# A change to a kernel

A Trainium2 kernel in raw Bass. Each change is traced through the code before it is run; then its result is given, and at the end why.

## The inputs

From the reference program:

~~~python
kernel_name = 'mk_cond_resid_d1_seqx_r2_324d77'
_drawn_inputs = setup_inputs
def setup_inputs(seed: int=0):
    np.random.seed(seed)
    _w = jnp.asarray
    def _rec_inputs():
        import jax
        import jax.numpy as jnp
        _rk = jax.random.key(seed)
        x = 7.22e-05 + 1 * jax.random.normal(jax.random.fold_in(_rk, 1), (16, 512, 1024), jnp.float32)
        _lenS = 512 - jax.random.randint(jax.random.fold_in(_rk, 7), (16,), 0, max(1, 512 // 4) + 1, jnp.int32)
        _lenS2 = 512 - jax.random.randint(jax.random.fold_in(_rk, 8), (16,), 0, max(1, 512 // 4) + 1, jnp.int32)
        cond_2048 = jax.random.bernoulli(jax.random.fold_in(_rk, 11), 0.5063, (16, 1024)).astype(jnp.float32)
        return (x, cond_2048)
    x, cond_2048 = _rec_inputs()
    def _L0_cond_setup():
        import jax, jax.numpy as jnp
        import numpy as np
        NH = 8
        NEG = -1e+30
        key = jax.random.key(seed)
        k1, k2, k3, k4 = jax.random.split(key, 4)
        B, D, T = (4, 512, 1024)
        x = jax.random.normal(k1, (B, D, T), dtype=jnp.float32)
        mask = jax.random.randint(k2, (B, T), 0, 2).astype(jnp.float32)
        lim = float(np.sqrt(6.0 / (D + D)))
        Wq = jax.random.uniform(k3, (D, D), dtype=jnp.float32, minval=-lim, maxval=lim)
        Wo = jax.random.uniform(k4, (D, D), dtype=jnp.float32, minval=-lim, maxval=lim)
        return {'x': x, 'mask': mask, 'Wq': Wq, 'Wo': Wo}
    _L0_cond_all = _L0_cond_setup()
    _L0_cond_in = {k: v for k, v in _L0_cond_all.items() if k in ('Wq', 'Wo')}
    del _L0_cond_all
    return {'x': x, 'cond_2048': cond_2048, 'L0_cond_Wq': _L0_cond_in['Wq'], 'L0_cond_Wo': _L0_cond_in['Wo']}
def setup_inputs(seed=0):
    import zlib
    import numpy as np
    out = dict(_drawn_inputs(seed))
    spreads = {}
    factors = {}
    for name, (base, spread) in spreads.items():
        noise = np.random.default_rng([zlib.crc32(name.encode()), seed]).standard_normal(out[name].shape)
        drawn = base * np.exp(spread * noise) if base else spread * noise
        out[name] = jnp.asarray(drawn.astype(out[name].dtype))
    for name, factor in factors.items():
        out[name] = (out[name] * factor).astype(out[name].dtype)
    return out
~~~

## The kernel

This version passes the check below. Parts that the changes do not touch are left out, as marked.

~~~python
from contextlib import ExitStack
import concourse.bass as bass
from concourse import mybir
P = 128
F32 = mybir.dt.float32
F32R = mybir.dt.float32r
BF16 = mybir.dt.bfloat16
F16 = mybir.dt.float16
I32 = mybir.dt.int32
ALU = mybir.AluOpType
ACT = mybir.ActivationFunctionType
AX = mybir.AxisListType
HEADS = 8
DK = 64
PAIRS = HEADS // 2
NEG = -1e30
SLOTS = 4
OPA, OPB, OPY, OPX = range(4)
PROJ_AT = [(0, 3), (1, 3), (2, 3), (4, 2), (4, 3), (5, 3), (6, 3), (7, 3)]
V_AT = (0, 1)
XT_AT = [(3, 1), (3, 2), (3, 3), (3, 4), (4, 0)]
OUT_AT = [(1, 2), (1, 4), (2, 0), (2, 2), (2, 3)]
XBAR_AT, W_AT = (7, 1), (7, 3)
RECIPROCAL_AT = [(2, 1), (2, 1), (3, 0), (3, 1)]
SCALE_AT = [(4, 1), (0, 0)]
CTX_LOW_AT = (2, 0)
MASKS_AT, MASKED_AT = (2, 4, 1), (3, 0)
SUM_AT = [(4, 0, 1), (4, 1, 0), (4, 1, 1), (5, 1, 0), (5, 1, 1), (5, 2, 1), (6, 1, 0), (6, 1, 1), (6, 2, 0)]
ADD_W_FROM, SCATTER_TAIL_FROM, GATHER_TAIL_FROM = 0, 5, 17
class Form:
    def __init__(self, name, NT, R, T, NP, NA, split):
        self.name, self.NT, self.R, self.T = name, NT, R, T
        self.C = NT * R
        self.H = self.C // 2
        self.NTALL = -(-T // R)
        self.RL = T - R * (self.NTALL - 1)
        self.NTAIL = self.NTALL - NT
        self.NP, self.NA = NP, NA
        self.split = split
    def rows(self, k):
        return self.RL if k == self.NTALL - 1 else self.R
def misc_jobs(form, has_prev, has_next):
    NT = form.NT
    table = {(h, k): [] for h in range(HEADS) for k in range(NT)}
    steps = list(table)
    for h in range(HEADS):
        if h % 2 == 1 and (h < 7 or has_next):
            table[h, V_AT[0]].append(("V", ((h + 1) // 2, 0)))
            table[h, V_AT[1]].append(("V", ((h + 1) // 2, 1)))
        if h > 0 or has_prev:
            table[h, 2].append(("L", h - 1))
    if has_prev:
        for k, at in enumerate(out_steps(form)):
            table[at].append(("out", k))
    for at, pair in zip(PROJ_AT, ((2, 1), (3, 0), (3, 1), (4, 0), (4, 1), (5, 0), (5, 1), (6, 0))):
        if at < (4, 0) or has_next:
            table[at].append(("proj", pair))
    if has_next:
        for k in range(NT):
            table[XT_AT[k] if form.split else (3, k)].append(("xT", k))
        table[XBAR_AT].append(("xbar", 0))
        table[W_AT].append(("w", 0))
    for h in range(HEADS - 1 + has_next):
        table[h, 0].append(("mT", h + 1))
    for jobs in table.values():
        assert all(name not in TWO_PARTS for name, _ in jobs[:-2])
    return table
TWO_PARTS = ("proj", "out", "w")
LATE = ("proj", "out", "w", "xT")
def out_steps(form):
    return OUT_AT if form.NT == 5 else \
        [(0, 5), (0, 5), (0, 6), (0, 6), (0, 7), (0, 7), (1, 1), (1, 3)]
def pool_jobs(form, has_prev, has_next):
    NT, NTAIL = form.NT, form.NTAIL
    table = {(h, k): [] for h in range(HEADS) for k in range(NT)}
    steps = list(table)
    scatters = [steps[steps.index(at) + (1 if form.split else 2)] for at in out_steps(form)]
    gathers = [max(steps[steps.index(at) + 2], (1, 4)) for at in scatters]
    for i in range(NTAIL):
        table[steps[ADD_W_FROM + i]].append(("add_w", i))
        table[steps[SCATTER_TAIL_FROM + i]].append(("scatter_tail", i))
    if has_prev:
        for i, at in enumerate(scatters):
            table[at].append(("scatter", i))
    if has_next:
        for i in range(NTAIL):
            table[steps[GATHER_TAIL_FROM + i]].append(("gather", NT + i))
        for i in range(NT):
            table[gathers[i]].append(("gather", i))
    return table
def masked_from(form):
    return MASKED_AT if form.split else (2, 4)
def vector_jobs(form, has_prev, has_next):
    table = {(h, k, a): [] for h in range(HEADS) for k in range(form.NT) for a in range(2)}
    for h in range(HEADS):
        if h > 0 or has_prev:
            for quarter, at in enumerate(RECIPROCAL_AT if form.split else [(2, 1), (3, 0), (3, 1), (4, 0)]):
                table[(h, *at)].append(("reciprocal", quarter))
            table[(h, *SCALE_AT[0]) if form.split else (h, 4, 1)].append(("scale", 0))
            if not form.split:
                table[h, 4, 1].append(("scale", 1))
        if form.split and (h > 1 or has_prev):
            table[(h, *SCALE_AT[1])].append(("scale", 1))
            if h % 2:
                table[(h, *CTX_LOW_AT)].append(("ctx_low", 0))
    if has_next:
        table[MASKS_AT if form.split else (2, 3, 1)].append(("masks", 0))
        steps = SUM_AT
        for i in range(1, form.NTALL):
            table[steps[i - 1]].append(("sum_tokens", i))
    return table
def front_jobs(form):
    return ([("xT", k, -1) for k in range(form.NT)] + [("proj", (0, 0), 0), ("proj", (0, 1), 0)]
            + [("V", (0, 0), 0), ("V", (0, 1), 0), ("proj", (1, 0), 0), ("proj", (1, 1), 0)]
            + [("proj", (2, 0), 0), ("mT", 0, 0), ("xbar", 0, -1), ("w", 0, -1)])
def tail_jobs(form):
    return [("L", -1, 0)] + [("out", k, 0) for k in range(form.NT)]
def with_banks(form):
    def give(jobs, start, two_back):
        out = []
        for i, (name, arg, back) in enumerate(jobs):
            out.append((name, arg, (start + i) % 2, two_back[-2]))
            two_back = [two_back[-1], (name, arg, back)]
        return out, two_back
    def give_table(table, start, two_back):
        steps = list(table)
        flat, two_back = give([(*job, 0) for at in steps for job in table[at]], start, two_back)
        flat = iter(flat)
        return {at: [next(flat) for _ in table[at]] for at in steps}, two_back
    def one_later(two_back):
        return [(name, arg, back - 1) for name, arg, back in two_back]
    def count(table):
        return sum(map(len, table.values()))
# ... lines 134 to 136 left out
    at = len(front)
# ... lines 138 to 143 left out
    return front, first, mid, last, tail
def at_least(eng, sem, value):
    if not isinstance(value, int) or value > 0:
        eng.wait_ge(sem, value)
def wait_alone(eng, sem, value, passed):
    if not isinstance(value, int) or value > 0:
        eng.wait_ge(sem, value)
        eng.sem_inc(passed, 1)
def attention_kernel(nc, x_rows, mask_t, wq, wqT, woT, out_rows, B, T, D):
    KD = D // P
    TT = T // P
    forms = [Form("small", 5, 108, T, 4, 2, True), Form("middle", 5, 116, T, 4, 2, True),
             Form("full", 8, 128, T, 2, 1, False)]
    SCALE = float(DK) ** -0.5
    with ExitStack() as ctx:
        def sb(name, shape, dt, stack=ctx):
            return stack.enter_context(nc.sbuf_tensor(name, shape, dt))
        def psum(name, shape, dt):
            return ctx.enter_context(nc.psum_tensor(name, shape, dt))
        def sem(name):
            return ctx.enter_context(nc.semaphore(name))
        ST = [psum(f"scores{i}", [P, 512], F32) for i in range(3)]
        MX = [psum(f"max_scores{i}", [P, 512], F32) for i in range(2)]
        CT = psum("ctx_psum", [P, 512], F32)
        MB = [psum(f"misc{i}", [P, 512], F32) for i in range(2)]
        G = sb("G", [P, KD, D], F32)
        ident = sb("ident", [P, P], F32)
        identR = sb("identR", [P, P], F32R)
        ones64 = sb("ones64", [P, DK], F32)
# ... lines 173 to 178 left out
        tokid = sb("tokid", [P, TT, B], F32)
        sems = {n: sem(n) for n in (
            "loaded mask_loaded consts_made iotas_made consts_cast mask_cast counted pos_step pos_done g_made g_kept "
            "place_step onehots_made perm_made idx_made jidx_made ops_cleared").split()}
        loaded, mask_loaded, consts_made, iotas_made, consts_cast, mask_cast, counted, pos_step, pos_done, g_made, \
            g_kept, place_step, onehots_made, perm_made, idx_made, jidx_made, ops_cleared = sems.values()
        s_ready, mx_ready, pv_done = sem("s_ready"), sem("mx_ready"), sem("pv_done")
        xT_ready, xbar_ready, w_ready = sem("xT_ready"), sem("xbar_ready"), sem("w_ready")
        proj_ready, v_ready, mT_ready = sem("proj_ready"), sem("v_ready"), sem("mT_ready")
        l_ready, out_ready = sem("l_ready"), sem("out_ready")
        exp_done, xT_kept, hi_done, v_kept = sem("exp_done"), sem("xT_kept"), sem("hi_done"), sem("v_kept")
        xbar_kept, w_kept, ct_kept, q_kept = sem("xbar_kept"), sem("w_kept"), sem("ct_kept"), sem("q_kept")
        whi_done, ctx_hi_done = sem("whi_done"), sem("ctx_hi_done")
        mx_red, mcol_done, mrow_done, lo_done = sem("mx_red"), sem("mcol_done"), sem("mrow_done"), sem("lo_done")
        ctx_done, xv_done, xsum_step, mask_step = sem("ctx_done"), sem("xv_done"), sem("xsum_step"), sem("mask_step")
        out_step, out_done, rsum_done = sem("out_step"), sem("out_done"), sem("rsum_done")
        recip_step, xlo_done, ctx_lo_done = sem("recip_step"), sem("xlo_done"), sem("ctx_lo_done")
        wlo_done = sem("wlo_done")
        pacc_step, idx_copied, tail_added = sem("pacc_step"), sem("idx_copied"), sem("tail_added")
        sp_passed, pool_passed = sem("sp_passed"), sem("pool_passed")
        dup = [sem(f"dup{i}") for i in range(SLOTS)]
        mrow_put = [sem(f"mrow_put{i}") for i in range(2)]
        gathered = [sem(f"gathered{i}") for i in range(TT)]
        scattered = [sem(f"scattered{i}") for i in range(TT)]
        gathered_tail = sem("gathered_tail")
        scattered_tail = [sem(f"scattered_tail{i}") for i in range(2)]
        start = ExitStack()
        mask_f = sb("mask_f", [P, TT, B], F32, start)
        mask_b = sb("mask_b", [P, TT, B], BF16, start)
        tri = sb("tri", [P, P], BF16, start)
        ones_b = sb("ones_b", [P, P], BF16, start)
        cnt = sb("cnt", [P, TT, B], F32, start)
        behind = sb("behind", [P, TT, B], F32, start)
# ... lines 212 to 214 left out
        for f, t in zip(forms, tensors):
            own = ExitStack()
            def keep(name, shape, dt, stack=own, t=t, f=f):
                t[name] = sb(f"{f.name}_{name}", shape, dt, stack)
# ... lines 219 to 240 left out
            keep("ops", [P, SLOTS, 4, f.C], F32R)
            keep("H", [P, 2, f.C], F32R)
            keep("L", [P, 2, f.C], F32R)
            if f.split:
                keep("Q", [P, 2, f.C], F32)
            keep("V", [P, 2, f.NT, P], F32)
            keep("Pt", [P, f.NP, 2, f.H], F32)
            keep("Pacc", [P, f.NA, 2, f.H], F32)
            keep("ctxraw", [P, f.H], F32)
            keep("rsum", [P, f.H], F32)
            keep("w", [P, 2, D], F32)
            keep("xbarT", [P, KD, P], F32)
            keep("xsum", [P, D], F32)
            keep("xv", [P, f.NA, D], F32)
            keep("mxp", [P, 2, f.NT, 2], F32)
            keep("mcol", [P, 2, f.NT], F32)
            keep("mrow", [f.NT, 2, f.R], F32R)
            if f.split:
                for name in ("wqT_hi", "wqT_lo", "woT_hi", "woT_lo"):
                    keep(name, [P, KD, D], F32R)
                keep("xcT_lo", [P, KD, f.C], F32R)
                keep("ctx", [P, 2, f.C], F32)
                keep("ctxT", [P, KD, f.C], F32R)
                keep("ctxT_lo", [P, KD, f.C], F32R)
            else:
                over = ExitStack()
                sb("under_wq", [P, KD, f.C - D], F32, over)
                wq_sb = sb("wq_sb", [P, KD, D], F32, over)
                over.close()
                keep("ctxT", [P, KD, f.C], F32)
                wqT_sb = sb("wqT_sb", [P, KD, D], F32, own)
# ... lines 272 to 275 left out
        def run_batches(eng, form, plan, batch, tail):
            front, first, mid, last, tail_plan = plan
            batch(0, 0, first, False, True)
            batch(1, 1, mid, True, True)
            with eng.Fori(2, B - 2, 2) as b:
                batch(b, 0, mid, True, True)
                batch(b + 1, 1, mid, True, True)
            batch(B - 2, 0, mid, True, True)
            batch(B - 1, 1, last, True, False)
            tail(tail_plan)
        def fitting_form(eng, body):
            eng.wait_ge(pos_done, 2)
            n = eng.value_load(n_max_i[0:1, 0:1], min_val=0, max_val=T)
            with eng.If(n <= forms[0].C):
                body(forms[0], tensors[0], plans[0])
            with eng.Else():
                with eng.If(n <= forms[1].C):
                    body(forms[1], tensors[1], plans[1])
                with eng.Else():
                    body(forms[2], tensors[2], plans[2])
        @block.sync
        def _(sp):
# ... lines 298 to 300 left out
            def body(f, t, plan):
                NT, R = f.NT, f.R
                def copy_operands(s, h):
                    slot, r0, stage = h % SLOTS, DK * (h % 2), (h // 2) % 2
                    hi = t["H"][r0:r0 + DK, stage, :]
                    lo = t["L"][r0:r0 + DK, stage, :]
                    wait_alone(sp, lo_done, s - h % 2 + 2, sp_passed)
                    wait_alone(sp, s_ready, 2 * NT * (s - SLOTS + 1), sp_passed)
                    for op, half, src in ((OPA, 0, hi), (OPA, 1, lo), (OPB, 0, hi), (OPB, 1, hi), (OPY, 0, hi),
                                          (OPX, 0, lo)):
                        sp.dma_start(t["ops"][DK * half:DK * half + DK, slot, op, :].bitcast(F32),
                                     src.bitcast(F32)).then_inc(dup[slot], 16)
                def put_max_row(s, h):
                    wait_alone(sp, mrow_done, s + 1, sp_passed)
                    sp.dma_start(t["ops"][DK:DK + 1, h % SLOTS, OPX, :].bitcast(F32).rearrange("o (k r) -> o k r", r=R),
                                 t["mrow"][:, h % 2, :].bitcast(F32)).then_inc(mrow_put[h % 2], 16)
# ... lines 317 to 321 left out
                def batch(b, par, table, has_prev, has_next):
                    for h in range(HEADS):
                        s = HEADS * b + h
                        if h < HEADS - 1 or has_next:
                            put_max_row(s + 1, h + 1)
                        if h < HEADS - 3 or has_next:
                            copy_operands(s + 3, h + 3)
# ... lines 329 to 331 left out
        def _(pool):
            nc.gpsimd.memset(ident[:], 0.0).then_inc(consts_made, 1)
            nc.gpsimd.memset(tri[:], 1.0).then_inc(consts_made, 1)
            nc.gpsimd.memset(ones_b[:], 1.0).then_inc(consts_made, 1)
            nc.gpsimd.memset(ones64[:], 1.0).then_inc(consts_made, 1)
            nc.gpsimd.memset(meanT[:], 1.0 / T).then_inc(consts_made, 1)
            nc.gpsimd.memset(tiny[:], 1e-30).then_inc(consts_made, 1)
            pool.wait_ge(consts_made, 6)
            nc.gpsimd.affine_select(out=ident[:], in_=ident[:], compare_op=ALU.not_equal, fill=1.0, base=0,
                                    pattern=[[-1, P]], channel_multiplier=1).then_inc(consts_made, 1)
            nc.gpsimd.affine_select(out=tri[:], in_=tri[:], compare_op=ALU.is_ge, fill=0.0, base=0,
                                    pattern=[[1, P]], channel_multiplier=-1).then_inc(consts_made, 1)
            nc.gpsimd.iota(tokid_i[:], pattern=[[P, TT], [0, B]], base=0, channel_multiplier=1).then_inc(iotas_made, 1)
            def body(f, t, plan):
                NT, R, NTALL, NTAIL = f.NT, f.R, f.NTALL, f.NTAIL
                nc.gpsimd.iota(t["tileno_i"][:], pattern=[[1, NTALL]], base=0, channel_multiplier=0).then_inc(iotas_made, 1)
                nc.gpsimd.iota(t["rowno_i"][:], pattern=[[1, R]], base=0, channel_multiplier=0).then_inc(iotas_made, 1)
                nc.gpsimd.iota(t["jidx_i"][:], pattern=[[R, NTALL]], base=0, channel_multiplier=1).then_inc(iotas_made, 1)
                nc.gpsimd.iota(t["boff_i"][:], pattern=[[T, B], [0, NTALL]], base=0, channel_multiplier=0).then_inc(iotas_made, 1)
                def copy_order(b, par, k):
                    copies = NT + (1 if NTAIL else 0)
                    if k == NT:
                        at_least(pool, scattered_tail[par], 8 * NTAIL * (b - par))
                        nc.gpsimd.tensor_copy(t["idx_cur"][:R, par, NT:], t["idx"][:R, b, NT:]).then_inc(idx_copied, 1)
                        wait_alone(pool, idx_copied, copies * b + NT + 1, pool_passed)
                    if k < NT:
                        at_least(pool, scattered[k], 16 * (b - 1))
                        nc.gpsimd.tensor_copy(t["idx_cur"][:R, par, k:k + 1],
                                              t["idx"][:R, b, k:k + 1]).then_inc(idx_copied, 1)
                        wait_alone(pool, idx_copied, copies * b + k + 1, pool_passed)
                def gather(b, par, k):
                    r = f.rows(k)
                    nc.gpsimd.indirect_dma_start(
                        out=t["xg"][:r, par, k, :], out_offset=None, in_=x_rows,
                        in_offset=bass.IndirectOffsetOnAxis(ap=t["idx_cur"][:r, par, k:k + 1], axis=0),
                    ).then_inc(gathered[k] if k < NT else gathered_tail, 16)
                def scatter(par, k, done):
                    r = f.rows(k)
                    nc.gpsimd.indirect_dma_start(
                        out=out_rows, in_=t["xg"][:r, par, k, :], in_offset=None,
                        out_offset=bass.IndirectOffsetOnAxis(ap=t["idx_cur"][:r, par, k:k + 1], axis=0),
                    ).then_inc(done, 16)
                def add_w(b, par, i):
                    if i == 0:
                        at_least(pool, w_kept, b + 1)
                        at_least(pool, xsum_step, (NTALL - 1) * (b + 1))
                    r, xk = f.rows(NT + i), t["xg"][:, par, NT + i, :]
                    nc.gpsimd.tensor_tensor(xk[:r], xk[:r], t["w"][:r, par, :], ALU.add).then_inc(tail_added, 1)
                def scatter_tail(b, par, i):
                    if i == 0:
                        wait_alone(pool, tail_added, NTAIL * (b + 1), pool_passed)
                    scatter(par, NT + i, scattered_tail[par])
                def job(name, arg, b, par):
                    if name == "scatter":
                        wait_alone(pool, out_done, NT * (b - 1) + arg + 1, pool_passed)
                        scatter(1 - par, arg, scattered[arg])
                    elif name == "gather":
                        if arg <= NT:
                            copy_order(b + 1, 1 - par, arg)
                        gather(b + 1, 1 - par, arg)
                    elif name == "add_w":
                        add_w(b, par, arg)
                    elif name == "scatter_tail":
                        scatter_tail(b, par, arg)
                def add_tile(s, h, k):
                    acc, p0 = t["Pacc"][:R, h % f.NA], (NT * h + k) % f.NP
                    if k == 1:
                        at_least(pool, l_ready, s - f.NA + 1)
                        other = t["Pt"][:R, (NT * h) % f.NP]
                    else:
                        pool.wait_ge(pacc_step, (NT - 1) * s + k - 1)
                        other = acc
                    pool.wait_ge(exp_done, 2 * (NT * s + k) + 2)
                    nc.gpsimd.tensor_tensor(acc, other, t["Pt"][:R, p0], ALU.add).then_inc(pacc_step, 1)
                pool.wait_ge(idx_made, 1)
                for k in range(NTALL):
                    if k <= NT:
                        copy_order(0, 0, k)
                    gather(0, 0, k)
                if f.split:
                    for i, (w, name) in enumerate(((wqT_sb, "wqT"), (woT_sb, "woT"))):
                        pool.wait_ge(whi_done, i + 1)
                        nc.gpsimd.tensor_tensor(t[name + "_lo"][:], w[:], t[name + "_hi"][:].bitcast(F32),
                                                ALU.subtract).then_inc(wlo_done, 1)
                pool.wait_ge(idx_made, 2)
                if f.split:
                    pool.wait_ge(wlo_done, 2)
                nc.gpsimd.memset(t["ops"][DK:P, :, OPX, :].bitcast(F32), 0.0).then_inc(ops_cleared, 1)
                nc.gpsimd.memset(t["ops"][DK:P, :, OPY, :].bitcast(F32), 0.0).then_inc(ops_cleared, 1)
                pool.wait_ge(ops_cleared, 2)
                nc.gpsimd.memset(t["ops"][DK:DK + 1, :, OPY, :].bitcast(F32), 1.0).then_inc(ops_cleared, 1)
                def batch(b, par, table, has_prev, has_next):
                    jobs = pool_jobs(f, has_prev, has_next)
                    for h in range(HEADS):
                        for k in range(NT):
                            if k > 0:
                                add_tile(HEADS * b + h, h, k)
                            for name, arg in jobs[h, k]:
                                job(name, arg, b, par)
                def tail(jobs):
                    for i in range(NT):
                        pool.wait_ge(out_done, NT * (B - 1) + i + 1)
                        scatter((B - 1) % 2, i, scattered[i])
                    for i in range(NT):
                        pool.wait_ge(scattered[i], 16 * B)
                    for par in range(2):
                        at_least(pool, scattered_tail[par], 8 * NTAIL * B)
                run_batches(pool, f, plan, batch, tail)
            fitting_form(pool, body)
        @block.scalar
        def _(act):
            act.wait_ge(consts_made, 8)
            def body(f, t, plan):
                NT, R, C, H = f.NT, f.R, f.C, f.H
# ... lines 446 to 452 left out
                def job(name, arg, bank, b, par):
                    if name == "xT":
                        act.wait_ge(xT_ready, NT * (b + 1) + arg + 1)
                        at_least(act, proj_ready, 2 * PAIRS * (b + 1))
                        nc.scalar.copy(t["xcT"][:, :, R * arg:R * arg + R],
                                       MB[bank][:, 0:KD * R].rearrange("p (c r) -> p c r", c=KD)).then_inc(xT_kept, 1)
                        if arg + 1 < NT:
                            zero_masked(b + 1, 1 - par, arg + 1)
                    elif name == "xbar":
                        act.wait_ge(xbar_ready, b + 2)
                        at_least(act, w_ready, b + 1)
                        nc.scalar.copy(t["xbarT"][:].rearrange("p k n -> p (k n)"), MB[bank][:, 0:KD * P]).then_inc(xbar_kept, 1)
                    elif name == "w":
                        act.wait_ge(w_ready, b + 2)
                        at_least(act, out_done, NT * b)
                        at_least(act, tail_added, f.NTAIL * b)
                        nc.scalar.copy(t["w"][:, 1 - par, :], MB[bank][:, 0:D]).then_inc(w_kept, 1)
                    elif name == "proj":
                        g, half = arg
                        p = PAIRS * b + g
                        act.wait_ge(proj_ready, 2 * p + half + 1)
                        at_least(act, lo_done, 2 * p - 2)
                        at_least(act, dup[(2 * g) % SLOTS], 96 * (2 * b + g // 2))
                        at_least(act, dup[(2 * g + 1) % SLOTS], 96 * (2 * b + g // 2))
                        at_least(act, v_ready, 2 * p - 2)
                        cols = slice(half * H, half * H + H)
                        q = MB[bank][:, 0:H]
                        if f.split:
                            nc.scalar.copy(t["Q"][:, g % 2, cols], q).then_inc(q_kept, 1)
                            act.wait_ge(q_kept, 2 * p + half + 1)
                            q = t["Q"][:, g % 2, cols]
                        nc.scalar.copy(t["H"][:, g % 2, cols], q).then_inc(hi_done, 1)
                    elif name == "V":
                        g, part = arg
                        p = PAIRS * b + g
                        n = min(4, NT - 4 * part)
                        act.wait_ge(v_ready, 2 * p + part + 1)
                        at_least(act, pv_done, NT * (2 * p - 2))
                        nc.scalar.copy(t["V"][:R, g % 2, 4 * part:4 * part + n, :],
                                       MB[bank][:R, 0:n * P].rearrange("r (k c) -> r k c", k=n)).then_inc(v_kept, 1)
                def keep_sums(s, bank):
                    act.wait_ge(l_ready, s + 1)
                    at_least(act, ctx_done, s)
                    nc.scalar.activation(t["rsum"][:], MB[bank][:, 0:H], ACT.Identity,
                                         bias=tiny[:, 0:1]).then_inc(rsum_done, 1)
                def max_row(h, b, s, bank):
                    act.wait_ge(mT_ready, s + 1)
                    at_least(act, mrow_put[h % 2], 16 * ((HEADS // 2) * b + h // 2))
                    nc.scalar.copy(t["mrow"][:, h % 2, :], MB[bank][:NT, 0:R]).then_inc(mrow_done, 1)
                def keep_ctx(s, h):
                    act.wait_ge(pv_done, NT * (s + 1))
                    at_least(act, ctx_done, s)
                    nc.scalar.copy(t["ctxraw"][:], CT[:, 0:H]).then_inc(ct_kept, 1)
                def ctx_high(b, pair):
                    act.wait_ge(ctx_done, HEADS * b + 2 * pair + 2)
                    at_least(act, out_ready, NT * b)
                    nc.scalar.copy(t["ctxT"][:, pair, :], t["ctx"][:, pair % 2, :]).then_inc(ctx_hi_done, 1)
                def zero_masked(b, par, k):
                    act.wait_ge(gathered[k], 16 * (b + 1))
                    if k == 0:
                        act.wait_ge(mask_step, 3 * (b + 1))
                    at_least(act, xT_ready, NT * b + k + 1 - f.NA)
                    nc.scalar.mul(t["xv"][:R, k % f.NA, :], t["xg"][:R, par, k, :],
                                  t["valid"][:R, par, k:k + 1]).then_inc(xv_done, 1)
# ... lines 517 to 556 left out
                def tail(jobs):
                    keep_ctx(HEADS * B - 1, HEADS - 1)
                    keep_sums(HEADS * B - 1, jobs[0][2])
                    if f.split:
                        ctx_high(B - 1, PAIRS - 1)
# ... lines 562 to 564 left out
        def _(dve):
# ... lines 566 to 569 left out
            dve.wait_ge(consts_made, 8)
            nc.vector.tensor_copy(identR[:], ident[:]).then_inc(consts_cast, 1)
            dve.wait_ge(counted, 1)
            nc.vector.tensor_copy(cnt[:].rearrange("p t b -> p (t b)"), ST[0][:, 0:TT * B]).then_inc(pos_step, 1)
            nc.vector.tensor_copy(n_all[:], ST[1][:, 0:B]).then_inc(pos_step, 1)
            dve.wait_ge(pos_step, 3)
            nc.vector.tensor_tensor(behind[:], tokid[:], cnt[:], ALU.subtract).then_inc(pos_step, 1)
            nc.vector.tensor_reduce(n_max[:], n_all[:], AX.X, ALU.max).then_inc(pos_step, 1)
            dve.wait_ge(pos_step, 5)
            nc.vector.tensor_tensor(behind[:], behind[:], n_all[:].unsqueeze(1).to_broadcast([P, TT, B]),
# ... lines 580 to 588 left out
            def body(f, t, plan):
                NT, R, C, H, NTALL = f.NT, f.R, f.C, f.H, f.NTALL
# ... lines 591 to 626 left out
                def masks(b, par):
                    n = n_all[:, bass.ds(b, 1)]
                    j = t["jidx"][:, 0:NT]
                    at_least(dve, exp_done, 2 * NT * HEADS * (b - 1))
                    at_least(dve, out_done, NT * (b - 1))
                    nc.vector.tensor_scalar(t["valid"][:, par, :], j, n, None, ALU.is_lt).then_inc(mask_step, 1)
                    nc.vector.tensor_scalar(t["inv"][:, par, :], j, n, None, ALU.is_ge).then_inc(mask_step, 1)
                    nc.vector.tensor_scalar(t["kbias"][:, par, :], j, n, NEG, ALU.is_ge, ALU.mult).then_inc(mask_step, 1)
                    dve.wait_ge(mask_step, 3 * (b + 1))
# ... lines 636 to 640 left out
                        at_least(dve, xbar_ready, b)
                        other = t["xg"][:R, par, 0, :]
                    else:
                        dve.wait_ge(xsum_step, (NTALL - 1) * b + k - 1)
                        other = acc[:r]
                    if k == NT:
                        at_least(dve, gathered_tail, 16 * f.NTAIL * (b + 1))
                    nc.vector.tensor_tensor(acc[:r], other, t["xg"][:r, par, k, :], ALU.add).then_inc(xsum_step, 1)
                def reduce_max(s, h, m):
                    dve.wait_ge(mx_ready, 2 * NT * s + m + 1)
                    nc.vector.tensor_reduce(t["mxp"][:R, h % 2, m // 2, m % 2:m % 2 + 1], MX[m % 2][:R, 0:H], AX.X,
                                            ALU.max).then_inc(mx_red, 1)
                    if m == 2 * NT - 1:
                        dve.wait_ge(mx_red, 2 * NT * (s + 1))
                        at_least(dve, mT_ready, s - 1)
                        nc.vector.tensor_reduce(t["mcol"][:R, h % 2, :], t["mxp"][:R, h % 2], AX.X, ALU.max,
                                                negate=True).then_inc(mcol_done, 1)
                def job(name, arg, bank, b, par, s):
                    if name == "proj":
                        g, half = arg
                        p = PAIRS * b + g
                        dve.wait_ge(hi_done, 2 * p + half + 1)
                        cols = slice(half * H, half * H + H)
                        q = t["Q"][:, g % 2, cols] if f.split else MB[bank][:, 0:H]
                        nc.vector.tensor_tensor(t["L"][:, g % 2, cols], q,
                                                t["H"][:, g % 2, cols].bitcast(F32), ALU.subtract).then_inc(lo_done, 1)
                    elif name == "out":
                        finish_tile(b - 1, 1 - par, arg, bank)
                    elif name == "xT" and f.split:
                        dve.wait_ge(xT_kept, NT * (b + 1) + arg + 1)
                        cols = slice(R * arg, R * arg + R)
                        nc.vector.tensor_tensor(t["xcT_lo"][:, :, cols],
                                                MB[bank][:, 0:KD * R].rearrange("p (c r) -> p c r", c=KD),
                                                t["xcT"][:, :, cols].bitcast(F32), ALU.subtract).then_inc(xlo_done, 1)
                def reciprocal(s, quarter):
                    dve.wait_ge(rsum_done, s + 1)
                    cols = slice(H * quarter // 4, H * (quarter + 1) // 4)
                    nc.vector.reciprocal(t["rsum"][:, cols], t["rsum"][:, cols]).then_inc(recip_step, 1)
                def ctx_low(b, pair):
                    dve.wait_ge(ctx_hi_done, PAIRS * b + pair + 1)
                    nc.vector.tensor_tensor(t["ctxT_lo"][:, pair, :], t["ctx"][:, pair % 2, :],
                                            t["ctxT"][:, pair, :].bitcast(F32), ALU.subtract).then_inc(ctx_lo_done, 1)
# ... lines 683 to 713 left out
                def finish_tile(b, par, k, bank):
                    xk = t["xg"][:R, par, k, :]
                    dve.wait_ge(out_ready, NT * b + k + 1)
                    dve.wait_ge(w_kept, b + 1)
                    at_least(dve, out_done, NT * b + k)
                    nc.vector.scalar_tensor_tensor(out=t["xsum"][:R], in0=MB[bank][:R, 0:D],
                                                   scalar=t["valid"][:R, par, k:k + 1], in1=xk, op0=ALU.mult,
                                                   op1=ALU.add).then_inc(out_step, 1)
                    dve.wait_ge(out_step, NT * b + k + 1)
                    nc.vector.scalar_tensor_tensor(out=xk, in0=t["w"][:R, par, :], scalar=t["inv"][:R, par, k:k + 1],
                                                   in1=t["xsum"][:R], op0=ALU.mult, op1=ALU.add).then_inc(out_done, 1)
# ... lines 725 to 759 left out
                def tail(jobs):
                    if f.split:
                        alone("scale", 1, B, B % 2, -2)
                    for name, arg, bank, before in jobs:
                        job(name, arg, bank, B, B % 2, HEADS * B - 1)
                        if name == "L":
                            for quarter in range(4):
                                alone("reciprocal", quarter, B, B % 2, -1)
                            for half in range(2):
                                alone("scale", half, B, B % 2, -1)
                            if f.split:
                                alone("ctx_low", 0, B, B % 2, -1)
# ... lines 772 to 774 left out
        def _(pe):
# ... lines 776 to 784 left out
            def body(f, t, plan):
                NT, R, C, H, NTALL = f.NT, f.R, f.C, f.H, f.NTALL
                def order(b, bank, col):
                    for tt in range(TT):
                        last = nc.tensor.matmul(bank[:R, col], t["hot_row"][:, tt, b, :], t["hot_tile"][:, tt, b, :],
                                                start=(tt == 0), stop=(tt == TT - 1))
                    last.then_inc(perm_made, 1)
# ... lines 792 to 806 left out
                def tile_cols(i):
                    return slice(R * i, R * i + R)
                def half_cols(i):
                    return slice(H * i, H * i + H)
                def pair_cols(i):
                    return slice(P * i, P * i + P)
                def max_scores(s, s4, h, m):
                    ops = t["ops"][:, h % SLOTS]
                    if m == 0:
                        pe.wait_ge(dup[h % SLOTS], 96 * (s4 + 1))
                    at_least(pe, mx_red, 2 * NT * s + m - 1)
                    nc.tensor.matmul(MX[m % 2][:R, 0:H], ops[:, OPA, tile_cols(m // 2)], ops[:, OPB, half_cols(m % 2)],
                                     start=True, stop=True).then_inc(mx_ready, 1)
# ... lines 820 to 834 left out
                def times_values(s, p, h, k):
                    if k == 0:
                        at_least(pe, ct_kept, s)
                        at_least(pe, v_kept, 2 * p + 2)
                    for half in range(2):
                        pe.wait_ge(exp_done, 2 * (NT * s + k) + half + 1)
                        last = nc.tensor.matmul(CT[DK * half:DK * half + DK, 0:H],
                                                t["V"][:R, (h // 2) % 2, k, DK * (h % 2):DK * (h % 2) + DK],
                                                t["Pt"][:R, (NT * h + k) % f.NP, half, :],
                                                start=(k == 0), stop=(k == NT - 1))
                    last.then_inc(pv_done, 1)
                def bank_left(name, arg, b):
# ... lines 847 to 854 left out
                    elif name == "V":
                        at_least(pe, v_kept, 2 * (PAIRS * b + arg[0]) + arg[1] + 1)
                    elif name == "mT":
                        at_least(pe, mrow_done, HEADS * b + arg + 1)
                    elif name == "L":
# ... lines 860 to 862 left out
                def product(out, left, left_whole, left_at, right, right_whole, right_at, c):
                    if not f.split:
                        return nc.tensor.matmul(out, left_whole[left_at], right_whole[right_at],
                                                start=(c == 0), stop=(c == KD - 1))
                    lefts = [t[n] for n in ((left + "_hi", left + "_lo") if left == "wqT" else (left, left + "_lo"))]
                    rights = [t[n] for n in ((right + "_hi", right + "_lo") if right == "woT" else (right, right + "_lo"))]
                    for i, (a, z) in enumerate(((0, 0), (0, 1), (1, 0))):
                        last = nc.tensor.matmul(out, lefts[a][left_at], rights[z][right_at],
                                                start=(c == 0 and i == 0), stop=(c == KD - 1 and i == 2))
                    return last
                def job(name, arg, bank, before, b, par, s, chunks=range(KD)):
                    mb = MB[bank]
                    if before and chunks[0] == 0:
                        bank_left(before[0], before[1], b + before[2])
                    if name == "xT":
                        pe.wait_ge(xv_done, NT * (b + 1) + arg + 1)
                        for c in range(KD):
                            last = nc.tensor.transpose(mb[:, R * c:R * c + R], t["xv"][:R, arg % f.NA, P * c:P * c + P],
                                                       ident[:R, :R])
                        last.then_inc(xT_ready, 1)
                    elif name == "xbar":
                        pe.wait_ge(xsum_step, (NTALL - 1) * (b + 2))
                        for c in range(KD):
                            last = nc.tensor.matmul(mb[:, P * c:P * c + P], t["xsum"][:R, P * c:P * c + P], meanT[:R, :],
                                                    start=True, stop=True)
                        last.then_inc(xbar_ready, 1)
                    elif name == "w":
                        if chunks[0] == 0:
                            pe.wait_ge(xbar_kept, b + 2)
                        for c in chunks:
                            last = nc.tensor.matmul(mb[:, 0:D], t["xbarT"][:, c, :], G[:, c, :],
                                                    start=(c == 0), stop=(c == KD - 1))
                        if c == KD - 1:
                            last.then_inc(w_ready, 1)
                    elif name == "proj":
# ... lines 898 to 900 left out
                        for c in chunks:
                            last = product(mb[:, 0:H], "wqT", wqT_sb, (slice(None), c, pair_cols(g % PAIRS)),
                                           "xcT", t["xcT"], (slice(None), c, half_cols(half)), c)
                        if c == KD - 1:
                            last.then_inc(proj_ready, 1)
                    elif name == "V":
                        g, part = arg
                        pe.wait_ge(q_kept if f.split else lo_done, 2 * (PAIRS * b + g) + 2)
                        for i in range(min(4, NT - 4 * part)):
                            cols = tile_cols(4 * part + i)
                            if f.split:
                                last = nc.tensor.transpose(mb[:R, P * i:P * i + P], t["Q"][:, g % 2, cols], ident[:])
                                continue
                            nc.tensor.matmul(mb[:R, P * i:P * i + P], t["H"][:, g % 2, cols], identR[:],
                                             start=True, stop=False)
                            last = nc.tensor.matmul(mb[:R, P * i:P * i + P], t["L"][:, g % 2, cols], identR[:],
                                                    start=False, stop=True)
                        last.then_inc(v_ready, 1)
                    elif name == "mT":
                        pe.wait_ge(mcol_done, s + 1)
                        nc.tensor.transpose(mb[:NT, 0:R], t["mcol"][:R, arg % 2, :], ident[:R, :R]).then_inc(mT_ready, 1)
                    elif name == "L":
                        pe.wait_ge(pacc_step, (NT - 1) * (s + 1))
                        for half in range(2):
                            last = nc.tensor.matmul(mb[DK * half:DK * half + DK, 0:H], ones64[:R, :],
                                                    t["Pacc"][:R, arg % HEADS % f.NA, half, :], start=True, stop=True)
                        last.then_inc(l_ready, 1)
                    elif name == "out":
                        if chunks[0] == 0:
                            pe.wait_ge(ctx_lo_done if f.split else ctx_done, (PAIRS if f.split else HEADS) * b)
                        for c in chunks:
                            last = product(mb[:R, 0:D], "ctxT", t["ctxT"],
                                           (slice(None), c, tile_cols(arg)),
                                           "woT", woT_sb, (slice(None), c, slice(None)), c)
                        if c == KD - 1:
                            last.then_inc(out_ready, 1)
                if f.split:
                    pe.wait_ge(wlo_done, 2)
                for (name, arg, bank, before), (_, _, b) in zip(plan[0], front_jobs(f)):
                    if before:
                        bank_left(*before)
                    if name == "mT":
                        for m in range(2 * NT):
                            max_scores(0, 0, 0, m)
# ... lines 945 to 948 left out
                def misc(jobs, b, par, s, part):
                    for name, arg, bank, before in jobs:
                        sj = s + 1 if name == "mT" else s - 1
                        if name in TWO_PARTS:
                            job(name, arg, bank, before, b, par, sj, range(KD // 2 * part, KD // 2 * (part + 1)))
                        elif part == (name in ("xT", "mT")):
                            job(name, arg, bank, before, b, par, sj)
                def batch(b, par, table, has_prev, has_next):
# ... lines 957 to 973 left out
                def tail(jobs):
                    times_values(HEADS * B - 1, PAIRS * B - 1, HEADS - 1, NT - 1)
                    for name, arg, bank, before in jobs:
                        job(name, arg, bank, before, B, B % 2, HEADS * B - 1)
                run_batches(pe, f, plan, batch, tail)
            fitting_form(pe, body)
def kernel(x, cond_2048, L0_cond_Wq, L0_cond_Wo):
# ... lines 981 to 984 left out
    B, D, T = x.shape
# ... lines 986 to 995 left out
    ins = [nc.dram_tensor(n, a.shape, F32, kind="ExternalInput").ap() for n, a in arrays.items()]
    out = nc.dram_tensor("out_rows", (B * T, D), F32, kind="ExternalOutput").ap()
# ... lines 998 to 1001 left out
~~~

## The check

Each version is built for the chip and then run in the instruction-level simulator with its race detector on. The run must end, and the outputs must be finite and agree with the reference within bounds. A version can fail by a data race, a semaphore race, a deadlock, NaN or inf, wrong values, a read of memory that it has not written, or a refusal by the build. The simulator fills memory that was never written with NaN and refuses most reads of bytes that still belong to an earlier tile.

## Change 1, to the kernel above

~~~diff
--- before.py
+++ after.py
@@ -21,6 +21,7 @@
 XT_AT = [(3, 1), (3, 2), (3, 3), (3, 4), (4, 0)]
 OUT_AT = [(1, 2), (1, 4), (2, 0), (2, 2), (2, 3)]
 XBAR_AT, W_AT = (7, 1), (7, 3)
+MT_AT = 1
 RECIPROCAL_AT = [(2, 1), (2, 1), (3, 0), (3, 1)]
 SCALE_AT = [(4, 1), (0, 0)]
 CTX_LOW_AT = (2, 0)
@@ -61,7 +62,7 @@
         table[XBAR_AT].append(("xbar", 0))
         table[W_AT].append(("w", 0))
     for h in range(HEADS - 1 + has_next):
-        table[h, 0].append(("mT", h + 1))
+        table[h, MT_AT].append(("mT", h + 1))
     for jobs in table.values():
         assert all(name not in TWO_PARTS for name, _ in jobs[:-2])
     return table
@@ -193,7 +194,7 @@
         ctx_done, xv_done, xsum_step, mask_step = sem("ctx_done"), sem("xv_done"), sem("xsum_step"), sem("mask_step")
         out_step, out_done, rsum_done = sem("out_step"), sem("out_done"), sem("rsum_done")
         recip_step, xlo_done, ctx_lo_done = sem("recip_step"), sem("xlo_done"), sem("ctx_lo_done")
-        wlo_done = sem("wlo_done")
+        wlo_done, mcol_padded = sem("wlo_done"), sem("mcol_padded")
         pacc_step, idx_copied, tail_added = sem("pacc_step"), sem("idx_copied"), sem("tail_added")
         sp_passed, pool_passed = sem("sp_passed"), sem("pool_passed")
         dup = [sem(f"dup{i}") for i in range(SLOTS)]
@@ -253,7 +254,7 @@
             keep("xsum", [P, D], F32)
             keep("xv", [P, f.NA, D], F32)
             keep("mxp", [P, 2, f.NT, 2], F32)
-            keep("mcol", [P, 2, f.NT], F32)
+            keep("mcol", [P, 2, P], F32)
             keep("mrow", [f.NT, 2, f.R], F32R)
             if f.split:
                 for name in ("wqT_hi", "wqT_lo", "woT_hi", "woT_lo"):
@@ -416,6 +417,8 @@
                 pool.wait_ge(idx_made, 2)
                 if f.split:
                     pool.wait_ge(wlo_done, 2)
+                nc.gpsimd.memset(t["mcol"][:, :, NT:], 0.0).then_inc(mcol_padded, 1)
+                pool.wait_ge(mcol_padded, 1)
                 nc.gpsimd.memset(t["ops"][DK:P, :, OPX, :].bitcast(F32), 0.0).then_inc(ops_cleared, 1)
                 nc.gpsimd.memset(t["ops"][DK:P, :, OPY, :].bitcast(F32), 0.0).then_inc(ops_cleared, 1)
                 pool.wait_ge(ops_cleared, 2)
@@ -653,7 +656,7 @@
                     if m == 2 * NT - 1:
                         dve.wait_ge(mx_red, 2 * NT * (s + 1))
                         at_least(dve, mT_ready, s - 1)
-                        nc.vector.tensor_reduce(t["mcol"][:R, h % 2, :], t["mxp"][:R, h % 2], AX.X, ALU.max,
+                        nc.vector.tensor_reduce(t["mcol"][:R, h % 2, 0:NT], t["mxp"][:R, h % 2], AX.X, ALU.max,
                                                 negate=True).then_inc(mcol_done, 1)
                 def job(name, arg, bank, b, par, s):
                     if name == "proj":
@@ -917,8 +920,9 @@
                                                     start=False, stop=True)
                         last.then_inc(v_ready, 1)
                     elif name == "mT":
+                        pe.wait_ge(mcol_padded, 1)
                         pe.wait_ge(mcol_done, s + 1)
-                        nc.tensor.transpose(mb[:NT, 0:R], t["mcol"][:R, arg % 2, :], ident[:R, :R]).then_inc(mT_ready, 1)
+                        nc.tensor.transpose(mb[:, 0:R], t["mcol"][:R, arg % 2, :], ident[:R, :R]).then_inc(mT_ready, 1)
                     elif name == "L":
                         pe.wait_ge(pacc_step, (NT - 1) * (s + 1))
                         for half in range(2):
~~~

### Trace

1. The hunks in order.
- `MT_AT = 1` is new. `misc_jobs` moves `("mT", h + 1)` from `table[h, 0]` to `table[h, MT_AT]`, so the order of misc jobs and their banks MB[0]/MB[1] change.
- A semaphore `mcol_padded` is added.
- `mcol` grows from `[P, 2, NT]` to `[P, 2, P]`.
- Pool clears `t["mcol"][:, :, NT:]`, increments `mcol_padded` and waits for 1.
- DVE reduces into `[:R, h % 2, 0:NT]`.
- PE waits for `mcol_padded`, then transposes 128 columns into `mb[:, 0:R]`.

2. Who writes the bytes that the wider transpose reads? Take the small form: NT = 5, R = 108. PE reads partitions 0..107, columns 0..127 of `mcol[:R, arg % 2, :]`. DVE writes columns 0..4 and Pool writes columns 5..127 of both buffers on all partitions. For the full form the split is 0..7 and 8..127. Every read element has a writer, under the name `mcol`.

3. Is the read ordered after both writers? `pe.wait_ge(mcol_padded, 1)` covers the Pool memset, whose own completion carries the increment. `pe.wait_ge(mcol_done, s + 1)` covers DVE. The pad is written once and DVE never touches it, so later trips need no new wait. Pool and DVE write disjoint bytes, so their mutual order is free. `mcol_padded` has one increment, from the single chosen form, and is never cleared, so its wait can be met in only one way.

4. Can the new wait close a cycle? Pool reaches the memset after `idx_made` 2 and, in split forms, `wlo_done` 2, which Pool itself increments after `whi_done`. Neither printed chain needs an mT. The front mT on PE follows `max_scores(0, 0, 0, m)`, which waits on `dup`, fed by SP. Pool does no add_tile before the memset. No cycle is printed here.

5. Is the transpose legal? The input is [R, 128] and `ident[:R, :R]` contracts over R partitions, giving 128 rows of R fp32. R is at most 128, so at most 512 bytes of one 2 KiB bank are written. Both operands are F32 and in SBUF. The output starts at partition 0. ACT still copies only `MB[bank][:NT, 0:R]`, and rows 0..NT-1 hold the same values as before; the zero rows are unread.

6. Does the wider write hit somebody else's bank contents? The Trainium skill's PSUM page makes the danger bank × quadrant, so 128 partitions now touch four quadrants rather than one. The bank is taken after `bank_left(before...)`, where `before` is the job two back, i.e. the last user of that bank. For an mT predecessor it waits `mrow_done`; for V it waits `v_kept`. The branches for xT, xbar, proj, w and out are left out.

7. The reordered table, split form, head 3, `has_next`:
- (3,0): V(2,0).
- (3,1): V(2,1), xT 0, mT 4.
- (3,2): L 2, xT 1.

With V(2,1) in bank x, xT 0 is in y, mT 4 in x, L in y, xT 1 in x. PE `misc` issues V in part 0, then xT and mT in part 1, which keeps the list order. mT waits for `v_kept` of V(2,1); V does not depend on mT. L waits for xT 0 to leave, a job of the previous step.

8. Could L in part 0 wait for a job that ACT or DVE handles too late (`LATE` names xT)? The table already had such adjacency: at (2,2) the list is L, out, and at (2,3) out, proj, where proj in part 0 needs the bank of the out at (2,2). That out is also in `LATE`, and is read by DVE. The placement by ACT and DVE within a step is left out (batch), so this is supported by a like case and not proved.

9. Head 7: (7,1) is V(4,1), xbar, mT 8. V and xbar go in part 0, mT in part 1. mT takes V's bank, L at (7,2) takes xbar's. xbar waits `xsum_step`, whose DVE work has no printed wait on mT 8. In the last batch range(7) gives mT up to head 7 at (6,1), and head 7 has none.

10. Does the assertion on `jobs[:-2]` hold? Full form (1,1): V, out, mT, so `jobs[:-2]` is [V], allowed. (3,1): V, xT, mT, allowed. (7,1): V, xbar, mT, allowed. Step 1 of other even heads holds mT alone. The assertion passes.

11. Is the mcol double buffer still safe? DVE's last reduce for s waits `mT_ready` ≥ s - 1, i.e. heads 0..s-2 transposed, and s-2 is the previous user of `h % 2`. For s = 2, count 1 is mT 0; for s = 9, count 8 is mT 7. mT remains in head order. `max_row` waits for `mrow_put`, and `put_max_row(s + 1)` waits for `mrow_done` s + 2, so the data still reaches OPX in order. How early PE issues the next head's scores is in a left-out line; step 1 of 5 or 8 leaves later steps for it. ACT's call of `max_row` receives a bank, but where it is called is also left out.

12. Space grows by 2·(128 - 8)·4 = 960 bytes in the full form. Its printed tensors: ops 65536; H, L, V, Pt 8192 each; Pacc 4096; ctxraw, rsum 2048 each; w 4096; xbarT, xsum, xv 6144; mxp, mcol, mrow 1216; ctxT 16384; wqT_sb 8192. That is 142720. Assuming xg is 32768, xcT 16384 and woT_sb 8192, the sum is 200064; G, ident, identR, ones64 and tokid add 9984, giving 210048. Left-out small tensors (meanT, indices, masks) may add 1–2 KiB against about 212992. The declarations are partly left out, so the total cannot be formed; the 960 bytes probably fit, with little left.

13. No printed access is unordered, unwritten or illegal. The riskiest new access is the PE read of the padded columns, closed by `pe.wait_ge(mcol_padded, 1)`. What remains is the tight SBUF total of the full form and a hidden fixed step for `max_row`, which would cause a stall. The forecast is a pass, with refusal for space as the main alternative.

Verdict before the run: it passes the check (chance of passing: 66 in 100).

### Result

The version passed the check. It also gave the right result on a Trainium2 chip.

## Why change 1 passed

A near version failed with a data race:

~~~text
RaceCondition: Serialization hazard (Pool instruction with Q7 core 4 writing SBUF partitions 64-79 then Pool instruction with Q7 core 0 writing SBUF partitions 64-79): the earlier instruction is Pool instruction #37 and engine Pool is only synchronized with Pool instructions through #36 when the current instruction issues; two Q7 cores both reading, or both writing, the same 16 SBUF partitions at the same time can corrupt data and hang the Pool engine (seen on trn2 hardware). Make the Pool engine wait for the earlier instruction's completion before it issues the current one.
Earlier instruction:
[cut]
~~~

From that version to this one:

~~~diff
--- before.py
+++ after.py
@@ -419,4 +419,5 @@
                     pool.wait_ge(wlo_done, 2)
                 nc.gpsimd.memset(t["mcol"][:, :, NT:], 0.0).then_inc(mcol_padded, 1)
+                pool.wait_ge(mcol_padded, 1)
                 nc.gpsimd.memset(t["ops"][DK:P, :, OPX, :].bitcast(F32), 0.0).then_inc(ops_cleared, 1)
                 nc.gpsimd.memset(t["ops"][DK:P, :, OPY, :].bitcast(F32), 0.0).then_inc(ops_cleared, 1)
~~~

The place most easily broken is on Pool, between two memsets of different tensors. The new `nc.gpsimd.memset(t["mcol"][:, :, NT:], 0.0)` starts at partition 0, so Q7 core 4 writes partitions 64-79. The next memset writes `t["ops"][DK:P, :, OPX, :]`, which starts at partition 64, so core 0 writes partitions 64-79. The bytes differ, but the partitions are the same.

The rule comes from the message: two Q7 cores both writing the same 16 partitions at once can corrupt data and hang Pool, so Pool must wait for the earlier completion. The Trainium skill's GPSIMD page adds that consecutive Pool instructions are no barrier between cores. `pool.wait_ge(mcol_padded, 1)` on Pool supplies that wait. The near version differs only by that line, and its message names core 4 and then core 0 on partitions 64-79.

The two `ops` memsets after it both start at partition 64, so each core keeps its own partitions. The last one follows `pool.wait_ge(ops_cleared, 2)`.

The widened transpose holds separately: Pool writes columns from `NT` up, DVE writes `0:NT`, and PE waits for both `mcol_padded` and `mcol_done`.

The trace in hindsight. Steps 2, 3 and 5 soundly close the PE read, but no step examines the two neighbouring Pool memsets. Step 13 names the PE read as riskiest, so the Pool wait that the near version lacked was never credited.

Step 12 has the growth of 960 bytes right, but its sums are false: "mxp, mcol, mrow 1216" counts the old `mcol`. With the new shape they take 128 + 1024 + 1024 = 2176 bytes. The items as step 12 lists them add up to 142528, not "142720". With the new `mcol` that sum is 143488, and with the assumed tensors kept "200064" should be 200832 and "210048" should be 210816.

Steps 6, 8 and 11 leaned on left-out bank and batch lines, step 12 on assumed tensors. The pass settles the doubt about space for this build, since all three forms are built into it. It settles the doubt about a stall only for the form that the tested masks select at run time in `fitting_form`.

To carry over. When a Pool instruction is added, compare its start partition with its Pool neighbours': if different Q7 cores then write the same 16 partitions, a Pool wait that shows the earlier one complete, or an explicit Pool drain, is needed even where the bytes are disjoint and another engine already waits.
